# A change to a kernel

A Trainium2 kernel in raw Bass. Each change is traced through the code before it is run; then its result is given, and at the end why.

## The inputs

From the reference program:

~~~python
kernel_name = 'mk_macaron_d1_jaxref_r4_582f08'
_drawn_inputs = setup_inputs
def setup_inputs(seed: int=0):
    np.random.seed(seed)
    _w = jnp.asarray
    def _L0_attn_setup():
        import jax, jax.numpy as jnp
        import numpy as np
        B, S, HID = (2, 512, 256)
        H, DH = (16, 64)
        RAMP = 32
        NEG = -1000000000.0
        def _split_heads(x):
            b, s, _ = x.shape
            return x.reshape(b, s, H, DH).transpose(0, 2, 1, 3)
        key = jax.random.key(seed)
        ks = jax.random.split(key, 6)
        sc = 1.0 / np.sqrt(HID)
        return {'query': jax.random.normal(ks[0], (B, S, HID), dtype=jnp.float32), 'Wq': jax.random.normal(ks[1], (HID, H * DH), dtype=jnp.float32) * sc, 'Wk': jax.random.normal(ks[2], (HID, H * DH), dtype=jnp.float32) * sc, 'Wv': jax.random.normal(ks[3], (HID, H * DH), dtype=jnp.float32) * sc, 'Wo': jax.random.normal(ks[4], (H * DH, HID), dtype=jnp.float32) * sc, 'span_val': jax.random.uniform(ks[5], (1, H, 1, 1), dtype=jnp.float32, minval=0.0, maxval=0.2)}
    _L0_attn_in = _L0_attn_setup()
    def _L0_ffn_setup():
        import jax, jax.numpy as jnp
        import numpy as np
        BLOCK = 16
        _GRID = jnp.array([0.0, 0.5, 1.0, 1.5, 2.0, 3.0, 4.0, 6.0], dtype=jnp.float32)
        _MID = jnp.array([0.25, 0.75, 1.25, 1.75, 2.5, 3.5, 5.0], dtype=jnp.float32)
        def fp4_quant_dequant(x):
            shape = x.shape
            xb = x.reshape(shape[:-1] + (shape[-1] // BLOCK, BLOCK))
            scale = jnp.max(jnp.abs(xb), axis=-1, keepdims=True) / 6.0
            scale = jnp.maximum(scale, jnp.float32(1e-12))
            xn = xb / scale
            idx = jnp.searchsorted(_MID, jnp.abs(xn))
            q = _GRID[idx] * jnp.sign(xn) * scale
            return q.reshape(shape)
        def fp4_linear(x, w):
            xq = fp4_quant_dequant(x)
            wq = fp4_quant_dequant(w)
            return jnp.einsum('bsk,nk->bsn', xq, wq)
        key = jax.random.key(seed)
        k1, k2, k3, k4 = jax.random.split(key, 4)
        H, I = (256, 704)
        x = jax.random.normal(k1, (4, 1024, H), dtype=jnp.float32)
        w_gate = jax.random.normal(k2, (I, H), dtype=jnp.float32) * 0.02
        w_up = jax.random.normal(k3, (I, H), dtype=jnp.float32) * 0.02
        w_down = jax.random.normal(k4, (H, I), dtype=jnp.float32) * 0.02
        return {'x': x, 'w_gate': w_gate, 'w_up': w_up, 'w_down': w_down}
    _L0_ffn_in = _L0_ffn_setup()
    _d = {'L0_attn_query': _L0_attn_in['query'], 'L0_attn_Wq': _L0_attn_in['Wq'], 'L0_attn_Wk': _L0_attn_in['Wk'], 'L0_attn_Wv': _L0_attn_in['Wv'], 'L0_attn_Wo': _L0_attn_in['Wo'], 'L0_attn_span_val': _L0_attn_in['span_val'], 'L0_ffn_w_gate': _L0_ffn_in['w_gate'], 'L0_ffn_w_up': _L0_ffn_in['w_up'], 'L0_ffn_w_down': _L0_ffn_in['w_down']}
    _x0 = _d['L0_attn_query']
    _d['L0_attn_query'] = jax.random.normal(jax.random.fold_in(jax.random.key(seed), 1), (8, 1024, 256), dtype=_x0.dtype)
    del _x0
    return _d
def setup_inputs(seed=0):
    import zlib
    import numpy as np
    out = dict(_drawn_inputs(seed))
    spreads = {}
    factors = {'L0_attn_span_val': 24.762}
    for name, (base, spread) in spreads.items():
        noise = np.random.default_rng([zlib.crc32(name.encode()), seed]).standard_normal(out[name].shape)
        drawn = base * np.exp(spread * noise) if base else spread * noise
        out[name] = jnp.asarray(drawn.astype(out[name].dtype))
    for name, factor in factors.items():
        out[name] = (out[name] * factor).astype(out[name].dtype)
    return out
~~~

## The kernel

This version passes the check below. Parts that the changes do not touch are left out, as marked.

~~~python
import math
from contextlib import ExitStack
import concourse.bass as bass
from concourse import mybir
F32 = mybir.dt.float32
F32R = mybir.dt.float32r
BF16 = mybir.dt.bfloat16
F16 = mybir.dt.float16
I32 = mybir.dt.int32
ALU = mybir.AluOpType
ACT = mybir.ActivationFunctionType
AX = mybir.AxisListType
WIDTH = {F32: 4, F32R: 4, I32: 4, BF16: 2, F16: 2}
P = 128
BATCH, SEQ, HID = 8, 1024, 256
HEADS, DH = 16, 64
# ... lines 17 to 19 left out
KT = HID // P
# ... lines 21 to 25 left out
UNROLL = 4
# ... lines 27 to 32 left out
PAIRS = HEADS // 2
TWINS = PAIRS // 2
QT = SEQ // P
# ... lines 36 to 47 left out
class Map:
    def __init__(self, nc, tag, at):
        self.nc, self.tag, self.at = nc, tag, at
    def __call__(self, name, shape, dt=F32):
        t = self.nc.alloc_sbuf_tensor_at(f"{self.tag}_{name}", shape, dt, offset=self.at)
        self.at += -(-math.prod(shape[1:]) * WIDTH[dt] // 32) * 32
        return t
def blocks_of(ap):
    return ap.rearrange("p (b e) -> p b e", e=QB)
def per_block(scale, n):
# ... lines 58 to 64 stand in the diff
NB = WIDE // QB
def at(hooks, place):
# ... lines 67 to 74 left out
def ffn_pass(nc, block, sem, sb, tag, src, dst, dram, wgt, reload, tail):
    with ExitStack() as ctx:
# ... lines 77 to 85 left out
        unit = sb("unit", [P, WIDE])
# ... lines 87 to 90 left out
        scale = sb("scale", [P, 2, NB])
# ... lines 92 to 94 left out
        xT = [sb(f"xT_{part}", [P, 2, KT, W2 // KT], F32R) for part in ("hi", "lo")]
# ... lines 96 to 98 left out
        hT = [sb(f"hT_{part}", [P, 2, IT, P], F32R) for part in ("hi", "lo")]
# ... lines 100 to 109 left out
        rows = lambda dram_ap, m: dram_ap.rearrange("(m p j) k -> m p (j k)", p=P, j=2)[m]
# ... lines 111 to 129 left out
        def _(sp):
# ... lines 131 to 134 left out
            def store(m, k):
                sp.wait_ge(sem("residual_done"), m + 1)
                sp.dma_start(rows(dst, m), x_out[:, k, :]).then_inc(sem(f"stored{k}"), 16)
# ... lines 138 to 140 left out
                        sp.dma_start(wgt[name][part][:].bitcast(F32), dram[name][part]).then_inc(sem("weights"), 16)
            def keep_weights(n):
                name, part, quarter = ("gu", "down")[n // 8], n // 4 % 2, n % 4
                have = wgt[name][part][:].bitcast(F32).rearrange("p a b -> p (a b)")
                cols = slice(quarter * have.shape[1] // 4, (quarter + 1) * have.shape[1] // 4)
                sp.dma_start(dram[name][part].rearrange("p a b -> p (a b)")[:, cols], have[:, cols]).then_inc(sem("weights"), 16)
# ... lines 147 to 152 left out
            at(before, "rows")
            for k in range(UNROLL):
                load_res(k, k)
            def body(i, k, r):
# ... lines 157 to 163 stand in the diff
                    store(done, (k + 1) % UNROLL)
                    if has(done + UNROLL):
                        load_res(done + UNROLL, (k + 1) % UNROLL)
            over_macros(sp, body, before)
            at(before, "end")
            for m in range(LAST - 2 * UNROLL + 2, MACROS):
# ... lines 170 to 176 stand in the diff
            at(before, START)
            nc.vector.memset(h_q[:, :, :, INNER:], 0.0).then_inc(sem("pad_zeroed"), 1)
            nc.vector.memset(power[:], -0.5).then_inc(sem("power"), 1)
            nc.vector.memset(zero[:], 0.0).then_inc(sem("power"), 1)
            def row_stats(m, k, turn):
                x = x_rows[:, k, :]
                dve.wait_ge(sem(f"x_loaded{k}"), turn * 16 + 16)
                for j in range(2):
                    nc.vector.bn_stats(stats[:, j, :], x[:, j * HID:(j + 1) * HID]).then_inc(sem("stats"), 1)
# ... lines 186 to 192 left out
                dve.wait_ge(sem("xT_hi"), m + 1)
                nc.vector.tensor_tensor(xT[1][:, par].rearrange("p k n -> p (k n)"), xT_ps[:],
                                        xT[0][:, par].rearrange("p k n -> p (k n)").bitcast(F32), ALU.subtract).then_inc(sem("xT_lo"), 1)
# ... lines 196 to 198 left out
                    dve.wait_ge(sem("unit"), m + AHEAD_X)
# ... lines 200 to 215 left out
                nc.vector.tensor_scalar(scale[:, par, blk], amax[:, blk], SIXTH, MIN_SCALE, ALU.mult, ALU.max).then_inc(sem("scale"), 1)
# ... lines 217 to 220 left out
                                        ALU.mult).then_inc(sem("unit"), 1)
            def to_codes(i):
                a, b = set_cols(i)
                dve.wait_ge(sem("coarse"), i + AHEAD_X + 1)
                nc.vector.scalar_tensor_tensor(out=total[:, a:b], in0=coarse[:, a:b], scalar=ROUND, in1=unit[:, a:b],
                                               op0=ALU.max, op1=ALU.subtract).then_inc(sem("total"), 1)
                if has(i - 1):
                    dve.wait_ge(sem("h_q"), 2 * i)
                if has(i + AHEAD_X - 1):
                    dve.wait_ge(sem("x_q"), i + AHEAD_X)
                dve.wait_ge(sem("total"), i + AHEAD_X + 1)
                nc.vector.scalar_tensor_tensor(out=code[:, a:b], in0=coarse[:, a:b], scalar=ROUND, in1=total[:, a:b],
                                               op0=ALU.max, op1=ALU.subtract).then_inc(sem("code"), 1)
# ... lines 234 to 267 left out
        def _(pool):
# ... lines 269 to 283 left out
                pool.wait_ge(sem("scale"), m + 1)
                if has(m - 1):
                    pool.wait_ge(sem("x_turned"), m)
# ... lines 287 to 290 left out
                pool.wait_ge(sem("scale"), m + AHEAD_X + 1)
# ... lines 292 to 306 left out
        def _(act):
# ... lines 308 to 313 left out
                act.wait_ge(sem("unit"), i + AHEAD_X + 1)
                nc.scalar.activation(coarse[:, a:b], unit[:, a:b], ACT.Abs, scale=2.0 ** 22).then_inc(sem("coarse"), 1)
            def out_rows(m, par):
                act.wait_ge(sem("x_turned"), m + 1)
                if has(m - 2):
                    act.wait_ge(sem("up_done"), 2 * m - 2)
                nc.scalar.activation(xT[0][:, par].rearrange("p k n -> p (k n)"), xT_ps[:], ACT.Copy).then_inc(sem("xT_hi"), 1)
# ... lines 321 to 326 left out
            def row_norm(m, k):
                act.wait_ge(sem("rstd"), m + 1)
                if has(m - 1):
                    act.wait_ge(sem("unit"), m)
# ... lines 331 to 334 left out
                for j in range(2):
                    nc.scalar.activation(raw[:, XCOL + j * HID:XCOL + (j + 1) * HID], raw[:, XCOL + j * HID:XCOL + (j + 1) * HID], ACT.Copy,
                                         scale=rstd[:, k % 2, j:j + 1]).then_inc(sem("xn"), 1)
# ... lines 338 to 368 left out
        def _(pe):
# ... lines 370 to 374 left out
                    pe.wait_ge(sem("xT_lo"), m)
                for n, (kt, j) in enumerate((kt, j) for kt in range(KT) for j in range(2)):
                    last = turn(xT_ps[:, n * P:(n + 1) * P], x_q[:, j * HID + kt * P:j * HID + (kt + 1) * P], n == 0, False)
                last.then_inc(sem("x_turned"), 1)
# ... lines 379 to 401 left out
                    pe.wait_ge(sem("xT_lo"), m + 1)
                    if reload and isinstance(m, int) and m == 0:
                        pe.wait_ge(sem("weights"), 64)
# ... lines 405 to 449 left out
            at(before, "weights")
            pe.wait_ge(sem("pad_zeroed"), 1)
            over_macros(pe, body, before)
NEG = -1e9
# ... lines 454 to 459 stand in the diff
VPART = (VCOLS, VHI)
CHUNK = 512
GROUP = CHUNK // P
ORDER = (7, 0, 5, 1, 6, 3, 4, 2)
UNITS = [(a, j) for a in range(2) for j in ORDER]
GROUPS = [(n, k0, min(GROUP, j + 1 - k0)) for n, (a, j) in enumerate(UNITS) for k0 in range(0, j + 1, GROUP)]
# ... lines 466 to 470 left out
NU, NG = len(UNITS), len(GROUPS)
# ... lines 472 to 474 left out
NO = NU // OSET
EBUF = 6
# ... lines 477 to 486 stand in the diff
    return r == PAIRS - 2 and b < BATCH - 1
def pair_steps(before, after, fresh, values, rows=False):
    q, k, v, turn_o, wo, turn_x = ([(kind, c, dg) for c in range(n)] for kind, n, dg in (
        ("q", 2, 1), ("k", 2, 1), ("v", 4, 1), ("o_turn", 2, -1), ("wo", 4, -1), ("x_turn", 4, 1)))
# ... lines 491 to 502 left out
    for n in range(NU):
        more = n + 2 < NU or after
        unit = ((n + 2) % NU, (n + 2) // NU)
        if more:
            steps.append(("scores",) + unit)
        for i in [i for i, (m, _, _) in enumerate(GROUPS) if m == n]:
            first = GROUPS[i][1] == 0
# ... lines 510 to 541 left out
OUT_PIECES = [("o_turn", 0), ("o_turn", 1), ("wo", 0), ("wo", 1), ("wo", 2), ("wo", 3)]
PIECES = ("x_turn", "q", "k", "v", "o_turn", "wo")
# ... lines 544 to 549 stand in the diff
    i, q = PA_CHUNKS[c]
    return 4 if i < 3 and q % 2 == 0 else 2
def kept_count(c):
    return 16 * sum(stores_of(d) for d in range(c % PA_SLOTS, c + 1, PA_SLOTS))
# ... lines 554 to 562 stand in the diff
    wide = IT * HID
    rows_of = t["h_q"][:].rearrange("p a b n -> p (a b n)")
    raw = [rows_of[:, 0:wide], rows_of[:, wide:2 * wide], t["x_out"][:].rearrange("p a n -> p (a n)")[:, 0:KT * INNER]]
    width = [wide, wide, KT * INNER]
    unit, total, code, coarse, scale = (t[n] for n in ("unit", "total", "code", "coarse", "scale"))
# ... lines 568 to 574 stand in the diff
    groups = [(g, k) for g in range(3) for k in range(KT)]
    def target(part, g, k):
        if g < 2:
            return wgt["gu"][part][:, k, g * INNER:(g + 1) * INNER]
# ... lines 579 to 581 left out
    def chunk(c):
        i, q = PA_CHUNKS[c]
        return rest[i][:, q * CHUNK:(q + 1) * CHUNK]
    def sync(sp):
        def first_loads():
            sp.dma_start(span[:], args["span"].rearrange("a h b c -> (a b c) h").broadcast_to([P, HEADS])).then_inc(sem("span"), 16)
            for g, name in enumerate(("gate", "up")):
                full = args[name][0:(IT - 1) * P, :].rearrange("(t p) k -> p t k", p=P)
                sp.dma_start(raw[g][:, :(IT - 1) * HID].rearrange("p (t k) -> p t k", k=HID), full).then_inc(sem(f"raw{g}"), 16)
                sp.dma_start(raw[g][0:INNER - (IT - 1) * P, (IT - 1) * HID:], args[name][(IT - 1) * P:, :]).then_inc(sem(f"raw{g}"), 16)
            sp.dma_start(raw[2].rearrange("p (t k) -> p t k", k=INNER),
                         args["down"].rearrange("(t p) k -> p t k", p=P)).then_inc(sem("raw2"), 16)
        def other_loads():
            for i in PA_ORDER:
                sp.dma_start(rest[i][:].rearrange("p (t n) -> p t n", t=KT if i < 3 else PAIRS),
                             args[names[i]].rearrange("(t p) n -> p t n", p=P)).then_inc(sem(f"rest{i}"), 16)
        def store(c):
            i, q = PA_CHUNKS[c]
            kt, at_half = q // 2, q % 2
# ... lines 601 to 607 stand in the diff
                    if at_half == 0:
                        sp.dma_start(dram["qk"][PAIRS:, :, i, part, kt, :].rearrange("r p c -> p r c"),
                                     cols[:, :2 * P].rearrange("p (r c) -> p r c", c=P)).then_inc(kept, 16)
                elif i == 2:
                    sp.dma_start(dram["wv"][at_half * 2:at_half * 2 + 2, :, part, kt, :].rearrange("r p c -> p r c"),
                                 cols.rearrange("p (r c) -> p r c", c=2 * P)).then_inc(kept, 16)
                    if at_half == 0:
                        sp.dma_start(dram["wv"][TWINS, :, part, kt, :], cols[:, :2 * P]).then_inc(kept, 16)
# ... lines 616 to 630 stand in the diff
        def first_sequence():
            all_stored()
            for k in range(UNROLL):
# ... lines 634 to 649 stand in the diff
                pool.wait_ge(sem("code"), g + 1)
                pool.wait_ge(sem("scale"), g + 1)
                for r in range(1 if g < 2 else KT):
                    n = width[g] if g < 2 else INNER
                    last = nc.gpsimd.tensor_tensor(blocks_of(wq[g][:, r * IPAD:r * IPAD + n]), blocks_of(code[:, r * n:(r + 1) * n]),
                                                   per_block(scale[:, parity[g], r * n // QB:(r + 1) * n // QB], n // QB), ALU.mult)
                    last.then_inc(sem("wq"), 1)
        def positions():
            nc.gpsimd.iota(index[:], [[P, QT]], base=0, channel_multiplier=1).then_inc(sem("index"), 1)
        def split(c):
# ... lines 660 to 675 stand in the diff
                nc.vector.memset(raw[g][64:P, (IT - 1) * HID:], 0.0).then_inc(sem("zeroed"), 1)
            nc.vector.memset(wq[2][:].rearrange("p (k n) -> p k n", n=IPAD)[:, :, INNER:], 0.0).then_inc(sem("zeroed"), 1)
        def largest(g):
# ... lines 679 to 681 left out
            nc.vector.tensor_reduce(amax[:, :nb], blocks_of(raw[g]), AX.X, ALU.max, apply_absolute_value=True).then_inc(sem("amax"), 1)
# ... lines 683 to 686 left out
            nc.vector.tensor_scalar(scale[:, parity[g], :nb], amax[:, :nb], SIXTH, MIN_SCALE, ALU.mult, ALU.max).then_inc(sem("scale"), 1)
# ... lines 688 to 690 left out
            nc.vector.tensor_tensor(blocks_of(unit[:, :width[g]]), blocks_of(raw[g]), per_block(recip[:, :nb], nb), ALU.mult).then_inc(sem("unit"), 1)
        def to_codes(g):
            w = width[g]
            dve.wait_ge(sem("coarse"), g + 1)
            nc.vector.scalar_tensor_tensor(out=total[:, :w], in0=coarse[:, :w], scalar=ROUND, in1=unit[:, :w],
                                           op0=ALU.max, op1=ALU.subtract).then_inc(sem("total"), 1)
            dve.wait_ge(sem("total"), g + 1)
            if g:
                dve.wait_ge(sem("wq"), g)
            nc.vector.scalar_tensor_tensor(out=code[:, :w], in0=coarse[:, :w], scalar=ROUND, in1=total[:, :w],
                                           op0=ALU.max, op1=ALU.subtract).then_inc(sem("code"), 1)
        def first_two():
# ... lines 703 to 706 left out
            dve.wait_ge(sem("unit"), 1)
# ... lines 708 to 711 left out
            dve.wait_ge(sem("unit"), 2)
        def scaled(count):
            dve.wait_ge(sem("wq"), count)
        def third():
            largest(2)
# ... lines 717 to 740 stand in the diff
            nc.vector.tensor_copy(at[:], index[:]).then_inc(sem("place"), 1)
            link(nc.vector.tensor_scalar(span_cols[:], span[:], float(SEQ), None, ALU.mult))
            dve.wait_ge(sem("place"), 1)
            link(nc.vector.tensor_tensor(mask[:], span_cols[:].unsqueeze(1).broadcast_to([P, QT, HEADS]),
                                         at[:].unsqueeze(2).broadcast_to([P, QT, HEADS]), ALU.add))
            link(nc.vector.tensor_scalar(mask[:], mask[:], 1.0 / SPAN_RAMP, 0.0, ALU.mult, ALU.max))
            link(nc.vector.tensor_scalar(keep["mask"][:], mask[:], 1.0, None, ALU.min))
            link(nc.vector.tensor_copy(keep["mask_hi"][:], keep["mask"][:]))
            link(nc.vector.tensor_tensor(keep["mask_lo"][:], keep["mask"][:], keep["mask_hi"][:], ALU.subtract))
        def first_norm():
# ... lines 751 to 759 left out
            nc.vector.tensor_scalar(x_var[:], x_moments[:, :, 1], LN_EPS, None, ALU.add).then_inc(sem("x_var"), 1)
            dve.wait_ge(sem("x_rstd"), 1)
# ... lines 762 to 768 stand in the diff
            pe.wait_ge(sem("wq"), g + 1 if g < 2 else 4)
            for r in range(IT):
                at_col = r * HID + k * P if g < 2 else k * IPAD + r * P
# ... lines 772 to 774 left out
        def rest(n):
# ... lines 776 to 781 left out
        def first_two():
# ... lines 783 to 787 left out
            pe.wait_ge(sem("split"), 2)
# ... lines 789 to 792 left out
            pe.wait_ge(sem("split"), 4)
        def fifth():
            pe.wait_ge(sem("split"), 5)
# ... lines 796 to 798 left out
            pe.wait_ge(sem("split"), 6)
        return {"weights": first_two, -1: ready, (1, "upped"): lambda: turn(4), (1, "gated"): lambda: rest(4), (1, "turned"): fifth, (1, "end"): sixth}
    def scalar(act):
        def coarsen(g):
            act.wait_ge(sem("unit"), g + 1)
# ... lines 804 to 810 left out
        def low(n):
            g, k = groups[n]
            act.wait_ge(sem("wide_rest"), n + 1)
            nc.scalar.activation(target(1, g, k), source(n, g), ACT.Copy).then_inc(sem("split"), 1)
# ... lines 815 to 819 left out
        def first_two():
            coarsen(0)
            coarsen(1)
            both(0)
# ... lines 824 to 862 stand in the diff
        var_eps, power, rstd = (sb(n, [P, QT]) for n in ("var_eps", "power", "rstd"))
        neg_max = sb("neg_max", [P, 4])
        twin_mask = sb("twin_mask", [P, QT, 4])
        o_raw = sb("o_raw", [P, NU, VCOLS])
# ... lines 867 to 875 stand in the diff
        side_ps = pb("side_ps", [P, CHUNK])
# ... lines 877 to 879 left out
        def over_pairs(eng, start, pair):
            start()
            for b in range(BATCH):
                first, last = b == 0, b == BATCH - 1
# ... lines 884 to 887 left out
                pair(b, PAIRS - 1, 1, True, not last, not last, None)
# ... lines 889 to 907 stand in the diff
                load_acc(0)
# ... lines 909 to 913 left out
            def store_acc(b, count):
                sp.wait_ge(sem("wo_added"), count * (4 * TWINS) + AHEAD["wo_added"])
                sp.dma_start(seq_rows(dst, b), acc[:]).then_inc(sem("stored"), 16)
            def pair(b, r, par, before, after, fresh, twin):
# ... lines 918 to 925 left out
                if par == 0:
# ... lines 927 to 933 stand in the diff
                    sp.wait_ge(sem("stored"), b * 16)
                    load_acc(b)
            def rest_free():
                sp.wait_ge(sem("k_done"), 2 * BATCH * PAIRS)
                sp.wait_ge(sem("v_done"), 2 * BATCH * PAIRS)
                sp.wait_ge(sem("w_qk0"), 16 * (BATCH * PAIRS // 2 + 1))
                sp.wait_ge(sem("w_qk1"), 16 * (BATCH * PAIRS // 2))
                sp.wait_ge(sem("w_v"), 32 * (BATCH * TWINS + 1))
                for par in range(2):
                    sp.wait_ge(sem(f"q_placed{par}"), 64 * (BATCH * PAIRS // 2))
# ... lines 944 to 950 left out
        def _(pool):
# ... lines 952 to 954 left out
            nc.gpsimd.affine_select(out=ident[:], in_=ident[:], compare_op=ALU.not_equal, fill=1.0, base=0,
# ... lines 956 to 961 stand in the diff
            pool.wait_ge(sem("power"), 1)
# ... lines 963 to 966 left out
            def masks(g, r):
# ... lines 968 to 970 left out
                nc.gpsimd.tensor_copy(twin_mask[:], keep["mask"][:, :, bass.ds(r * 2, 4)]).then_inc(sem("twin_mask"), 2)
            def values(g, r, par):
# ... lines 973 to 977 left out
                for c in range(2):
                    pool.wait_ge(sem("v_masked"), 2 * g + (2 * c + 2 - 2 * par))
                    pool.sem_inc(sem("passed_pool"), 1)
                    rows = slice(c * (QT // 2), (c + 1) * (QT // 2))
# ... lines 982 to 1012 left out
        def _(pe):
# ... lines 1014 to 1025 left out
                    pe.wait_ge(sem("w_v"), g * 16 + 32)
# ... lines 1027 to 1049 left out
                    last.then_inc(sem("x_turned"), 1)
# ... lines 1051 to 1061 left out
                    pe.wait_ge(sem("w_out"), gp * 8 + 8)
# ... lines 1063 to 1112 left out
                        pe.wait_ge(sem("xT_lo"), 4)
# ... lines 1114 to 1118 left out
                pe.wait_ge(sem("wo_added"), g * 2 - (2 if par else 4) + AHEAD["wo_added"])
# ... lines 1120 to 1144 left out
        def _(act):
            def copy_side(out, done, count, signal, scale=1.0, bank=side_ps):
                act.wait_ge(sem(done), count)
                nc.scalar.activation(out, bank[:], ACT.Copy, scale=scale).then_inc(sem(signal), 1)
# ... lines 1149 to 1160 stand in the diff
                nc.scalar.activation(e_rows[:, n % 4, :w], e_rows[:, n % 4, :w], ACT.Exp, bias=neg_max[:, n % 4:n % 4 + 1],
                                     scale=-1.0).then_inc(sem("exp_done"), 1)
            def turn_hi(i, g):
# ... lines 1164 to 1166 left out
                nc.scalar.activation(eT[0][:, i % EBUF, :count * P], t_ps[i % TBUF][:, :count * P], ACT.Copy, scale=PSCALE).then_inc(sem("eT_hi"), 1)
# ... lines 1168 to 1200 left out
            tail["scalar"] = {-1: outputs}
        @block.vector
# ... lines 1203 to 1215 stand in the diff
                    dve.wait_ge(sem("v_cols"), 2 * g + AHEAD["v_cols"])
                    tiles = slice(2 * c, 2 * c + 2)
                    nc.vector.tensor_tensor(v_masked[:, tiles].rearrange("p t a d -> p (t a) d"), bank[:].rearrange("p (r d) -> p r d", d=DH),
                                            twin_mask[:, tiles].rearrange("p t a -> p (t a)").unsqueeze(2).broadcast_to([P, 8, DH]),
                                            ALU.mult).then_inc(sem("v_masked"), 1)
                elif kind == "o_turn":
                    o = [oT[s][:, par_p, c * GROUP:(c + 1) * GROUP].rearrange("p j n -> p (j n)") for s in range(2)]
# ... lines 1223 to 1240 stand in the diff
                dve.wait_ge(sem("eT_hi"), g * NG + (i + 1))
                nc.vector.scalar_tensor_tensor(out=eT[1][:, i % EBUF, :count * P], in0=t_ps[i % TBUF][:, :count * P], scalar=PSCALE,
                                               in1=eT[0][:, i % EBUF, :count * P], op0=ALU.mult, op1=ALU.subtract).then_inc(sem("eT_lo"), 1)
            def normalise(step, g, par):
                if step == 0:
                    dve.wait_ge(sem("o_sum"), g + (1 + AHEAD["o_sum"]))
                    nc.vector.scalar_tensor_tensor(out=den[:], in0=o_sum[:, :, DH + 1], scalar=SUM_EPS, in1=o_sum[:, :, DH],
                                                   op0=ALU.mult, op1=ALU.add).then_inc(sem("den"), 1)
# ... lines 1249 to 1276 left out
            def pair(b, r, par, before, after, fresh, twin):
                g = b * PAIRS + r
                for kind, i, dg in pair_steps(before, after, turns_rows(b, r), par == 1, starts_rows(b, r)):
# ... lines 1280 to 1289 left out
                    elif kind.endswith("_lo"):
                        if kind == "wo_lo" and i == 0:
                            dve.wait_ge(sem("acc_loaded"), b * 16 + (0 if isinstance(r, int) and r == 0 else 16))
                        piece(kind[:-3], i, g + 1, g - 1, 1 - par)
            def sums():
                for step in range(2):
                    normalise(step, BATCH * PAIRS - 1, 1)
            def outputs(*pieces):
                for n in pieces:
# ... lines 1299 to 1305 stand in the diff
            tail["vector"] = {-2: sums, -1: lambda: outputs(0, 1), 0: lambda: outputs(2, 3, 4, 5)}
    return tail
def ffn_buffers(sb):
    return {"gu": [sb(f"w_gu_{part}", [P, KT, 2 * INNER], F32R) for part in ("hi", "lo")],
            "down": [sb(f"w_down_{part}", [P, IT, HID], F32R) for part in ("hi", "lo")]}
def macaron(nc, args, out):
    dram = {
# ... lines 1313 to 1322 stand in the diff
    with ExitStack() as ctx:
        keep = {
# ... lines 1325 to 1339 stand in the diff
        at_sem, sem = Sems(nc, ctx, "at"), Sems(nc, ctx, "ffn2")
        block = ctx.enter_context(nc.Block())
        tail = attention(nc, block, at_sem, at_sb, rows[0], rows[1], dram, keep, given)
        sb = Map(nc, "ffn2", nc.sbuf_base)
        ffn_pass(nc, block, sem, sb, "ffn2", rows[1], y, dram, ffn_buffers(sb), True, tail)
# ... lines 1345 to 1361 left out
~~~

## The check

Each version is built for the chip and then run in the instruction-level simulator with its race detector on. The run must end, and the outputs must be finite and agree with the reference within bounds. A version can fail by a data race, a semaphore race, a deadlock, NaN or inf, wrong values, a read of memory that it has not written, or a refusal by the build. The simulator fills memory that was never written with NaN and refuses most reads of bytes that still belong to an earlier tile.

## Change 1, to the kernel above

~~~diff
--- before.py
+++ after.py
@@ -58,7 +58,7 @@
     return scale.unsqueeze(2).broadcast_to([scale.shape[0], n, QB])
 AHEAD_X = 3
 FIRST, LAST = -4, MACROS + 3
-HEAD = 5 * UNROLL
+HEAD = 6 * UNROLL
 START = "start"
 WIDE = 2 * INNER + 2 * HID
 XCOL = 2 * INNER
@@ -157,7 +157,7 @@
                 if has(i) and has(i + UNROLL):
                     sp.wait_ge(sem("xn"), 2 * i + 2)
                     load_rows(i + UNROLL, k)
-                if isinstance(i, int) and UNROLL <= i < HEAD and not reload:
+                if isinstance(i, int) and UNROLL <= i < UNROLL + 16 and not reload:
                     keep_weights(i - UNROLL)
                 done = i - 2 * UNROLL + 1
                 if has(done):
@@ -170,7 +170,7 @@
                 store(m, m % UNROLL)
             for k in range(UNROLL):
                 sp.wait_ge(sem(f"stored{k}"), 16 * (MACROS // UNROLL))
-            sp.wait_ge(sem("weights"), 64 if reload else 16 * (HEAD - UNROLL))
+            sp.wait_ge(sem("weights"), 64 if reload else 16 * 16)
         @block.vector
         def _(dve):
             before = hooks_of(tail, "vector", dve)
@@ -454,6 +454,8 @@
 SPAN_RAMP = 33.0
 SUM_EPS = 1e-8
 BIGGEST = 3.0e38
+XSCALE = 2.0 ** 10
+EARLY, LATE = 60 * 1024, 132 * 1024
 PSCALE = 2.0 ** 14
 VHI = DH + 2
 VCOLS = 2 * VHI
@@ -477,10 +479,7 @@
 TBUF = 3
 def score_chunks(j):
     w = P * (j + 1)
-    if w <= CHUNK:
-        return [(0, 0, max(w, 2 * P))]
-    first = CHUNK if w - CHUNK >= 2 * P else w - 2 * P
-    return [(CHUNK - first, 0, first), (CHUNK, first, w - first)]
+    return [(0, 0, w)] if w <= CHUNK else [(0, 0, CHUNK), (CHUNK, CHUNK, w - CHUNK)]
 def starts_rows(b, r):
     return isinstance(r, int) and r == 0 and not (isinstance(b, int) and b == BATCH - 1)
 def turns_rows(b, r):
@@ -544,6 +543,7 @@
 AHEAD = {"exp_done": 2, "max_done": 2, "eT_lo": TBUF, "value_done": NG + 1, "o_copied": OBUF, "wo_added": 5, "v_cols": 2, "turned": NG,
          "o_sum": 1}
 PA_ORDER = (0, 1, 2, 3)
+PA_FIRST = 6
 PA_CHUNKS = [(i, q) for i in PA_ORDER for q in range(4)]
 PA_SLOTS = 4
 def stores_of(c):
@@ -554,9 +554,9 @@
 def prepare(nc, sem, sb, args, dram, wgt, keep, given, src, t):
     names = ("wq", "wk", "wv", "wo")
     rest = [sb("raw_" + n, [P, 2048]) for n in names]
-    half = [[sb(f"{part}{s}", [P, CHUNK], F32R) for s in range(PA_SLOTS)] for part in ("hi", "lo")]
+    half = [[sb(f"{part}{s}", [P, CHUNK], F16) for s in range(PA_SLOTS)] for part in ("hi", "lo")]
     wq = [sb(f"q_{n}", [P, 2 * IPAD]) for n in ("gate", "up", "down")]
-    big, expo, flip, unscale = (sb(n, [P, 1]) for n in ("big", "expo", "flip", "unscale"))
+    big, expo, flip, unscale = (sb(n, [P, 4]) for n in ("big", "expo", "flip", "unscale"))
     span, span_cols = sb("span", [P, HEADS]), sb("span_cols", [P, HEADS])
     index, at = sb("index", [P, QT], I32), sb("place", [P, QT])
     mask = sb("mask", [P, QT, HEADS])
@@ -568,7 +568,7 @@
     amax, tied, recip = (t[n] for n in ("amax", "tied", "recip"))
     low, high, own = t["gu_ps"][:, 0:2].rearrange("p b n -> p (b n)"), t["gu_ps"][:, 2:4].rearrange("p b n -> p (b n)"), t["hT_ps"][:]
     banks = [low, high, own, high, own, own]
-    biggest_of = sb("biggest_of", [P, P])
+    biggest_of = sb("biggest_of", [P, P, 4])
     x_stats, x_moments = sb("x_stats", [P, QT, 6]), sb("x_moments", [P, QT, 2])
     x_var, x_power, x_rstd = (sb(n, [P, QT]) for n in ("x_var", "x_power", "x_rstd"))
     parity = (1, 0, 1)
@@ -601,7 +601,7 @@
             kept = sem(f"kept{c % PA_SLOTS}")
             sp.wait_ge(sem("lo"), c + 1)
             for part in range(2):
-                cols = half[part][c % PA_SLOTS][:].bitcast(F32)
+                cols = half[part][c % PA_SLOTS][:]
                 if i < 2:
                     sp.dma_start(dram["qk"][at_half * 4:at_half * 4 + 4, :, i, part, kt, :].rearrange("r p c -> p r c"),
                                  cols.rearrange("p (r c) -> p r c", c=P)).then_inc(kept, 16)
@@ -616,15 +616,15 @@
                 else:
                     sp.dma_start(dram["wo"][q, :, :, part, :], cols.rearrange("p (h n) -> p h n", h=2)).then_inc(kept, 16)
         def spread_largest():
-            sp.wait_ge(sem("big"), 1)
-            sp.dma_start(dram["big"].rearrange("a p -> p a"), big[:]).then_inc(sem("big_out"), 16)
+            sp.wait_ge(sem("big"), 4)
+            sp.dma_start(dram["big"].rearrange("(p a) -> p a", a=4), big[:]).then_inc(sem("big_out"), 16)
             sp.wait_ge(sem("big_out"), 16)
-            sp.dma_start(biggest_of[:], dram["big"].broadcast_to([P, P])).then_inc(sem("biggest"), 16)
+            sp.dma_start(biggest_of[:].rearrange("p n a -> p (n a)"), dram["big"].unsqueeze(0).broadcast_to([P, 4 * P])).then_inc(sem("biggest"), 16)
         def before_step(step):
             if step == 3:
                 spread_largest()
-            if step >= 2:
-                store(step - 2)
+            if step >= PA_FIRST + 2:
+                store(step - PA_FIRST - 2)
         def all_stored():
             for s in range(PA_SLOTS):
                 sp.wait_ge(sem(f"kept{s}"), kept_count(len(PA_CHUNKS) - PA_SLOTS + s))
@@ -634,16 +634,16 @@
                 sp.wait_ge(t["pass_sem"](f"stored{k}"), 16)
             sp.dma_start(given["x"][:], src.rearrange("(b j p) k -> b p j k", b=BATCH, p=P)[0]).then_inc(sem("x_first"), 16)
             for r in range(2):
-                sp.dma_start(given[f"w_qk{r}"][:].rearrange("p w s k c -> p (w s k c)").bitcast(F32),
+                sp.dma_start(given[f"w_qk{r}"][:].rearrange("p w s k c -> p (w s k c)"),
                              dram["qk"][r].rearrange("p w s k c -> p (w s k c)")).then_inc(sem("w_first"), 16)
             for part in range(2):
-                sp.dma_start(given["w_v"][:, part].rearrange("p k c -> p (k c)").bitcast(F32),
+                sp.dma_start(given["w_v"][:, part].rearrange("p k c -> p (k c)"),
                              dram["wv"][0, :, part].rearrange("p k c -> p (k c)")).then_inc(sem("w_first"), 16)
         def first_loaded():
             sp.wait_ge(sem("w_first"), 64)
             sp.wait_ge(sem("x_first"), 16)
         return {START: first_loads, "rows": other_loads, MACROS - UNROLL + 1: first_sequence, "end": first_loaded,
-                **{step: (lambda step=step: before_step(step)) for step in range(1, len(PA_CHUNKS) + 2)}}
+                **{step: (lambda step=step: before_step(step)) for step in range(1, PA_FIRST + len(PA_CHUNKS) + 2)}}
     def gpsimd(pool):
         def scaled(*which):
             for g in which:
@@ -660,16 +660,15 @@
             pool.wait_ge(sem("hi"), c + 1)
             if c >= PA_SLOTS:
                 pool.wait_ge(sem(f"kept{c % PA_SLOTS}"), kept_count(c - PA_SLOTS))
-            pool.wait_ge(t["pass_sem"]("unit"), c + 1 + AHEAD_X)
+            pool.wait_ge(t["pass_sem"]("unit"), c + PA_FIRST + 1 + AHEAD_X)
             hi, lo = half[0][c % PA_SLOTS], half[1][c % PA_SLOTS]
-            nc.gpsimd.tensor_tensor(lo[:], chunk(c), hi[:].bitcast(F32), ALU.subtract).then_inc(sem("lo"), 1)
+            nc.gpsimd.tensor_tensor(lo[:], chunk(c), hi[:], ALU.subtract).then_inc(sem("lo"), 1)
         def third():
             scaled(2)
-            split(0)
         def first_root():
             pool.wait_ge(sem("x_var"), 2)
             nc.gpsimd.tensor_tensor(x_rstd[:], x_var[:], x_power[:], ALU.pow).then_inc(sem("x_rstd"), 1)
-        return {LAST: first_root, START: positions, "weights": lambda: scaled(0), -3: lambda: scaled(1), 1: third, **{c + 1: (lambda c=c: split(c)) for c in range(1, len(PA_CHUNKS))}}
+        return {LAST: first_root, START: positions, "weights": lambda: scaled(0), -3: lambda: scaled(1), 1: third, **{c + PA_FIRST + 1: (lambda c=c: split(c)) for c in range(len(PA_CHUNKS))}}
     def vector(dve):
         def zero_rest():
             for g in range(2):
@@ -717,24 +716,33 @@
             to_units(2)
             to_codes(2)
         def third_out():
-            largest_v()
+            largest_of(0)
+            largest_of(1)
             scaled(4)
         n = [0]
         def link(ins):
             n[0] += 1
             ins.then_inc(sem("dve_step"), 1)
             dve.wait_ge(sem("dve_step"), n[0])
-        def largest_v():
-            dve.wait_ge(sem("rest2"), 16)
-            nc.vector.tensor_reduce(big[:], rest[2][:], AX.X, ALU.max, apply_absolute_value=True).then_inc(sem("big"), 1)
+        def largest_of(i):
+            dve.wait_ge(sem(f"rest{i}"), 16)
+            nc.vector.tensor_reduce(big[:, i:i + 1], rest[i][:], AX.X, ALU.max, apply_absolute_value=True).then_inc(sem("big"), 1)
+        def other_largest():
+            largest_of(2)
+            largest_of(3)
         def powers():
             dve.wait_ge(sem("biggest"), 16)
-            link(nc.vector.tensor_reduce(big[:], biggest_of[:], AX.X, ALU.max))
-            link(nc.vector.tensor_scalar(big[:], big[:], 1e-30, None, ALU.max))
+            link(nc.vector.tensor_reduce(big[:], biggest_of[:].rearrange("p n a -> p a n"), AX.X, ALU.max))
+            link(nc.vector.tensor_scalar(big[:, 0:2], big[:, 0:2], 1e-9, None, ALU.max))
+            link(nc.vector.tensor_scalar(big[:, 2:4], big[:, 2:4], 1e-30, None, ALU.max))
             link(nc.vector.tensor_scalar(expo[:].bitcast(I32), big[:].bitcast(I32), EXP_MASK, None, ALU.bitwise_and))
             link(nc.vector.tensor_scalar(flip[:].bitcast(I32), expo[:].bitcast(I32), EXP_MASK, None, ALU.bitwise_xor))
             link(nc.vector.tensor_scalar(flip[:], flip[:], 32.0, None, ALU.mult))
-            nc.vector.tensor_scalar(unscale[:], expo[:], 1.0 / 64.0, None, ALU.mult).then_inc(sem("powers"), 1)
+            link(nc.vector.tensor_scalar(unscale[:], expo[:], 1.0 / 64.0, None, ALU.mult))
+            link(nc.vector.tensor_scalar(keep["mask"][:], keep["mask"][:], 1.0 / XSCALE, None, ALU.mult))
+            link(nc.vector.scalar_tensor_tensor(out=keep["s_scale"][:], in0=unscale[:, 0:1], scalar=1.0 / DH, in1=unscale[:, 1:2], op0=ALU.mult, op1=ALU.mult))
+            link(nc.vector.scalar_tensor_tensor(out=keep["s_raise"][:], in0=flip[:, 0:1], scalar=float(DH), in1=flip[:, 1:2], op0=ALU.mult, op1=ALU.mult))
+            nc.vector.tensor_tensor(keep["o_scale"][:], unscale[:, 2:3], unscale[:, 3:4], ALU.mult).then_inc(sem("powers"), 1)
         def masks():
             dve.wait_ge(sem("span"), 16)
             dve.wait_ge(sem("index"), 1)
@@ -762,7 +770,7 @@
             for j in range(QT):
                 nc.vector.tensor_scalar(xn[:, j, :], x[:, j, :], x_moments[:, j, 0:1], x_rstd[:, j:j + 1],
                                         ALU.subtract, ALU.mult).then_inc(sem("xn_first"), 1)
-        return {START: first_two, LAST: first_norm, -3: lambda: to_codes(1), -2: lambda: scaled(2), (0, "rows out"): third, 1: third_out, 6: powers}
+        return {START: first_two, LAST: first_norm, -3: lambda: to_codes(1), -2: lambda: scaled(2), (0, "rows out"): third, 1: third_out, 2: other_largest, 6: powers}
     def tensor(pe):
         def turn(n):
             (g, k), bank = groups[n], banks[n]
@@ -824,39 +832,40 @@
         def hi_of(c):
             i, q = PA_CHUNKS[c]
             act.wait_ge(sem(f"rest{i}"), 16)
-            if i >= 2:
-                act.wait_ge(sem("powers"), 1)
-                nc.scalar.activation(chunk(c), chunk(c), ACT.Copy, scale=(flip if i == 2 else unscale)[:, 0:1]).then_inc(sem("even"), 1)
-                act.wait_ge(sem("even"), c - 7)
+            act.wait_ge(sem("powers"), 1)
+            nc.scalar.activation(chunk(c), chunk(c), ACT.Copy, scale=flip[:, i:i + 1]).then_inc(sem("even"), 1)
+            act.wait_ge(sem("even"), c + 1)
             if c >= PA_SLOTS:
                 act.wait_ge(sem(f"kept{c % PA_SLOTS}"), kept_count(c - PA_SLOTS))
             nc.scalar.activation(half[0][c % PA_SLOTS][:], chunk(c), ACT.Copy).then_inc(sem("hi"), 1)
         def third():
             coarsen(2)
-            hi_of(0)
         def fourth():
             high(4)
-            hi_of(1)
         def fifth():
             low(4)
             high(5)
         return {"weights": first_two, -1: lambda: both(2), (0, "normed"): third, (1, "normed"): fourth, (1, "gated"): fifth, (1, "end"): lambda: low(5),
-                **{(c, "normed"): (lambda c=c: hi_of(c)) for c in range(2, len(PA_CHUNKS))}}
+                **{(c + PA_FIRST, "normed"): (lambda c=c: hi_of(c)) for c in range(len(PA_CHUNKS))}}
     return {"sync": sync, "gpsimd": gpsimd, "vector": vector, "tensor": tensor, "scalar": scalar}
 def attention(nc, block, sem, sb, src, dst, dram, keep, given):
     tail = {}
     with ExitStack() as ctx:
         pb = lambda name, shape, dt=F32: ctx.enter_context(nc.psum_tensor("at_" + name, shape, dt))
+        base = nc.sbuf_base
         x, xn, w_v = (given[n] for n in ("x", "xn", "w_v"))
         w_qk = [given[f"w_qk{i}"] for i in range(2)]
-        xT = [sb(f"xT_{part}", [P, KT, SEQ], F32R) for part in ("hi", "lo")]
-        side = {n: [sb(f"{n}_{part}", [P, SEQ], F32R) for part in ("hi", "lo")] for n in "qk"}
-        q_st, kh_st, kl_st = ([[sb(f"{n}{i}{a}", [P, SEQ], F32R) for a in range(2)] for i in range(2)] for n in ("q_st", "kh_st", "kl_st"))
+        xT = [sb(f"xT_{part}", [P, KT, SEQ], F16) for part in ("hi", "lo")]
+        side = {n: [sb(f"{n}_{part}", [P, SEQ], F16) for part in ("hi", "lo")] for n in "qk"}
+        sb.at = base + EARLY
+        q_st, kh_st, kl_st = ([[sb(f"{n}{i}{a}", [P, SEQ], F16) for a in range(2)] for i in range(2)] for n in ("q_st", "kh_st", "kl_st"))
         e_rows = sb("e_rows", [P, 4, SEQ])
+        strip = sb("strip", [P, SEQ])
         v_masked = sb("v_masked", [P, QT, 4, DH])
+        sb.at = base + LATE
         v_cols = [sb(f"v_cols{i}", [P, QT, 2, VCOLS], F16) for i in range(2)]
         eT = [sb(f"eT_{part}", [P, EBUF, CHUNK], F16) for part in ("hi", "lo")]
-        w_out = sb("w_out", [P, 2, 2, HID], F32R)
+        w_out = sb("w_out", [P, 2, 2, HID], F16)
         acc = sb("acc", [P, QT, HID])
         stats = sb("stats", [P, QT, 6])
         moments = sb("moments", [P, QT, 2])
@@ -867,9 +876,8 @@
         o_sum = sb("o_sum", [P, NU, VHI])
         den, rden = (sb(n, [P, NU]) for n in ("den", "rden"))
         o_norm = sb("o_norm", [P, QT, 2, DH])
-        oT = [sb(f"oT_{part}", [P, 2, QT, P], F32R) for part in ("hi", "lo")]
+        oT = [sb(f"oT_{part}", [P, 2, QT, P], F16) for part in ("hi", "lo")]
         ident = sb("ident", [P, P])
-        strip = sb("strip", [P, SEQ])
         s_ps = [pb("s_ps0", [P, 2 * CHUNK]), pb("s_ps1", [P, CHUNK])]
         t_ps = [pb(f"t_ps{i}", [P, CHUNK]) for i in range(TBUF)]
         o_ps = [pb(f"o_ps{i}", [P, CHUNK]) for i in range(OBUF)]
@@ -889,19 +897,19 @@
         @block.sync
         def _(sp):
             def load_qk(r, par):
-                sp.dma_start(w_qk[par][:].rearrange("p w s k c -> p (w s k c)").bitcast(F32),
+                sp.dma_start(w_qk[par][:].rearrange("p w s k c -> p (w s k c)"),
                              dram["qk"][r].rearrange("p w s k c -> p (w s k c)")).then_inc(sem(f"w_qk{par}"), 16)
             def load_v(twin):
                 for part in range(2):
-                    sp.dma_start(w_v[:, part].rearrange("p k c -> p (k c)").bitcast(F32),
+                    sp.dma_start(w_v[:, part].rearrange("p k c -> p (k c)"),
                                  dram["wv"][twin, :, part].rearrange("p k c -> p (k c)")).then_inc(sem("w_v"), 16)
             def place(g, par):
                 for n, tiles in (("q", [(q_st, 0, 0), (q_st, 1, 1)]), ("k", [(kh_st, 0, 0), (kh_st, 0, 1), (kl_st, 1, 0), (kl_st, 1, 1)])):
                     sp.wait_ge(sem(f"{n}_lo"), 2 * g + 2)
                     for st, part, half in tiles:
                         for a in range(2):
-                            sp.dma_start(st[par][a][half * DH:(half + 1) * DH, :].bitcast(F32),
-                                         side[n][part][a * DH:(a + 1) * DH, :].bitcast(F32)).then_inc(sem(f"{n}_placed{par}"), 16)
+                            sp.dma_start(st[par][a][half * DH:(half + 1) * DH, :],
+                                         side[n][part][a * DH:(a + 1) * DH, :]).then_inc(sem(f"{n}_placed{par}"), 16)
             def start():
                 for name, count in (("x_loaded", 16), ("w_qk0", 16), ("w_qk1", 16), ("w_v", 32)):
                     sp.sem_inc(sem(name), count)
@@ -927,7 +935,7 @@
                     sp.wait_ge(sem("v_masked"), g * 2 + 4)
                     load_v(twin)
                     sp.wait_ge(sem("wo_added"), g * 2 + AHEAD["wo_added"])
-                    sp.dma_start(w_out[:].rearrange("p h s n -> p (h s n)").bitcast(F32),
+                    sp.dma_start(w_out[:].rearrange("p h s n -> p (h s n)"),
                                  dram["wo"][twin - 1].rearrange("p h s n -> p (h s n)")).then_inc(sem("w_out"), 16)
                 if isinstance(r, int) and r == 0 and before:
                     store_acc(b - 1, b)
@@ -956,6 +964,8 @@
                                     pattern=[[-1, P]], channel_multiplier=1).then_inc(sem("consts"), 1)
             nc.gpsimd.affine_select(out=strip[:, SEQ - P:], in_=strip[:, SEQ - P:], compare_op=ALU.is_ge, fill=-NEG, base=0,
                                     pattern=[[-1, P]], channel_multiplier=1).then_inc(sem("masked"), 1)
+            pool.wait_ge(sem("masked"), 1)
+            nc.gpsimd.tensor_scalar(strip[:, SEQ - P:], strip[:, SEQ - P:], keep["s_raise"][:, 0:1], None, ALU.mult).then_inc(sem("masked"), 1)
             for vc in v_cols:
                 nc.gpsimd.memset(vc[:, :, :, DH + 1], 1.0).then_inc(sem("v_ones"), 1)
                 nc.gpsimd.memset(vc[:, :, :, VCOLS - 1], 0.0).then_inc(sem("v_ones"), 1)
@@ -1149,12 +1159,12 @@
             def piece(kind, c, g, gp, par_p=1, bank=side_ps):
                 cols = slice(c * CHUNK, (c + 1) * CHUNK)
                 if kind in ("q", "k"):
-                    copy_side(side[kind][0][:, cols], f"{kind}_done", 2 * g + (c + 1), f"{kind}_hi", -1.0 / DH if kind == "q" else 1.0, bank)
+                    copy_side(side[kind][0][:, cols], f"{kind}_done", 2 * g + (c + 1), f"{kind}_hi", (-1.0 if kind == "q" else 1.0) / XSCALE, bank)
                 elif kind == "o_turn":
                     act.wait_ge(sem("wo_added"), 2 * gp - (2 if par_p else 0) + AHEAD["wo_added"])
                     copy_side(oT[0][:, par_p, c * GROUP:(c + 1) * GROUP].rearrange("p j n -> p (j n)"), "o_turned", 2 * gp + (c + 1), "oT_hi", 1.0, bank)
                 elif kind == "x_turn":
-                    copy_side(xT[0][:, c // 2, (c % 2) * CHUNK:(c % 2 + 1) * CHUNK], "x_turned", g + (c + 1), "xT_hi", 1.0, bank)
+                    copy_side(xT[0][:, c // 2, (c % 2) * CHUNK:(c % 2 + 1) * CHUNK], "x_turned", g + (c + 1), "xT_hi", XSCALE, bank)
             def exp(n, g, par):
                 w = P * (UNITS[n][1] + 1)
                 act.wait_ge(sem("max_done"), g * NU + (n + 1 + AHEAD["max_done"]))
@@ -1203,13 +1213,13 @@
         def _(dve):
             def split_side(out, hi, ready, count, signal, scale=1.0, bank=side_ps):
                 dve.wait_ge(sem(ready), count)
-                nc.vector.scalar_tensor_tensor(out=out, in0=bank[:], scalar=scale, in1=hi.bitcast(F32),
+                nc.vector.scalar_tensor_tensor(out=out, in0=bank[:], scalar=scale, in1=hi,
                                                op0=ALU.mult, op1=ALU.subtract).then_inc(sem(signal), 1)
             def piece(kind, c, g, gp, par_p=1, bank=side_ps):
                 cols = slice(c * CHUNK, (c + 1) * CHUNK)
                 if kind in ("q", "k"):
                     hi, lo = side[kind]
-                    split_side(lo[:, cols], hi[:, cols], f"{kind}_hi", 2 * g + (c + 1), f"{kind}_lo", -1.0 / DH if kind == "q" else 1.0, bank)
+                    split_side(lo[:, cols], hi[:, cols], f"{kind}_hi", 2 * g + (c + 1), f"{kind}_lo", (-1.0 if kind == "q" else 1.0) / XSCALE, bank)
                 elif kind == "v":
                     dve.wait_ge(sem("v_done"), 2 * g + (c + 1))
                     dve.wait_ge(sem("twin_mask"), g + 2)
@@ -1223,18 +1233,19 @@
                     split_side(o[1], o[0], "oT_hi", 2 * gp + (c + 1), "oT_lo", 1.0, bank)
                 elif kind == "x_turn":
                     out = [xT[s][:, c // 2, (c % 2) * CHUNK:(c % 2 + 1) * CHUNK] for s in range(2)]
-                    split_side(out[1], out[0], "xT_hi", g + (c + 1), "xT_lo", 1.0, bank)
+                    split_side(out[1], out[0], "xT_hi", g + (c + 1), "xT_lo", XSCALE, bank)
                 elif kind == "wo":
                     dve.wait_ge(sem("wo_done"), 2 * gp - 2 + (c + 1))
                     rows = acc[:, 2 * c:2 * c + 2, :].rearrange("p j k -> p (j k)")
-                    nc.vector.tensor_tensor(rows, bank[:], rows, ALU.add).then_inc(sem("wo_added"), 1)
+                    nc.vector.scalar_tensor_tensor(out=rows, in0=bank[:], scalar=keep["o_scale"][:, 0:1], in1=rows,
+                                                   op0=ALU.mult, op1=ALU.add).then_inc(sem("wo_added"), 1)
             def row_max(n, g):
                 a, j = UNITS[n]
                 col = score_chunks(j)[0][0]
                 w = P * (j + 1)
                 dve.wait_ge(sem("scores_done"), g * NU + (n + 1))
                 dve.wait_ge(sem("turned"), g * NG + (LAST_GROUP[(n - 4) % NU] + 1 + (n - 4) // NU * NG + AHEAD["turned"]))
-                nc.vector.tensor_tensor_reduce(e_rows[:, n % 4, :w], s_ps[n % 2][:, col:col + w], strip[:, SEQ - w:], 1.0, BIGGEST,
+                nc.vector.tensor_tensor_reduce(e_rows[:, n % 4, :w], s_ps[n % 2][:, col:col + w], strip[:, SEQ - w:], keep["s_scale"][:, 0:1], BIGGEST,
                                                ALU.add, ALU.min, neg_max[:, n % 4:n % 4 + 1]).then_inc(sem("max_done"), 1)
             def turn_lo(i, g):
                 n, k0, count = GROUPS[i]
@@ -1299,7 +1310,7 @@
                     kind, c = OUT_PIECES[n]
                     piece(kind, c, None, BATCH * PAIRS - 1, 1, end_ps[n % 3])
             nc.vector.memset(power[:], -0.5).then_inc(sem("power"), 1)
-            dve.wait_ge(sem("masked"), 1)
+            dve.wait_ge(sem("masked"), 2)
             for name in ("eT_lo", "wo_added", "max_done"):
                 dve.sem_inc(sem(name), AHEAD[name])
             over_pairs(dve, start, pair)
@@ -1313,10 +1324,10 @@
         "gu": [nc.dram_tensor(f"gu_{part}", (P, KT, 2 * INNER), F32, kind="Internal").ap() for part in ("hi", "lo")],
         "down": [nc.dram_tensor(f"down_{part}", (P, IT, HID), F32, kind="Internal").ap() for part in ("hi", "lo")],
     }
-    dram["big"] = nc.dram_tensor("biggest_v", (1, P), F32, kind="Internal").ap()
-    dram["qk"] = nc.dram_tensor("w_qk_split", (PAIRS + 2, P, 2, 2, KT, P), F32, kind="Internal").ap()
-    dram["wv"] = nc.dram_tensor("w_v_split", (TWINS + 1, P, 2, KT, 2 * P), F32, kind="Internal").ap()
-    dram["wo"] = nc.dram_tensor("w_out_split", (TWINS, P, 2, 2, HID), F32, kind="Internal").ap()
+    dram["big"] = nc.dram_tensor("biggest", (4 * P,), F32, kind="Internal").ap()
+    dram["qk"] = nc.dram_tensor("w_qk_split", (PAIRS + 2, P, 2, 2, KT, P), F16, kind="Internal").ap()
+    dram["wv"] = nc.dram_tensor("w_v_split", (TWINS + 1, P, 2, KT, 2 * P), F16, kind="Internal").ap()
+    dram["wo"] = nc.dram_tensor("w_out_split", (TWINS, P, 2, 2, HID), F16, kind="Internal").ap()
     rows = [nc.dram_tensor(f"rows{i}", (TOKENS, HID), F32, kind="Internal").ap() for i in range(2)]
     x = args["x"].rearrange("b s k -> (b s) k")
     y = out.rearrange("b s k -> (b s) k")
@@ -1325,15 +1336,18 @@
             "mask": ctx.enter_context(nc.sbuf_tensor("keep_mask", [P, QT, HEADS], F32)),
             "mask_hi": ctx.enter_context(nc.sbuf_tensor("keep_mask_hi", [P, QT, HEADS], F16)),
             "mask_lo": ctx.enter_context(nc.sbuf_tensor("keep_mask_lo", [P, QT, HEADS], F16)),
+            "s_scale": ctx.enter_context(nc.sbuf_tensor("keep_s_scale", [P, 1], F32)),
+            "s_raise": ctx.enter_context(nc.sbuf_tensor("keep_s_raise", [P, 1], F32)),
+            "o_scale": ctx.enter_context(nc.sbuf_tensor("keep_o_scale", [P, 1], F32)),
         }
         at_sb = Map(nc, "at", nc.sbuf_base)
         given = {n: at_sb(n, [P, QT, HID]) for n in ("x", "xn")}
-        given.update({f"w_qk{i}": at_sb(f"w_qk{i}", [P, 2, 2, KT, P], F32R) for i in range(2)})
-        given["w_v"] = at_sb("w_v", [P, 2, KT, 2 * P], F32R)
+        given.update({f"w_qk{i}": at_sb(f"w_qk{i}", [P, 2, 2, KT, P], F16) for i in range(2)})
+        given["w_v"] = at_sb("w_v", [P, 2, KT, 2 * P], F16)
         with ExitStack() as first:
             sem, prep_sem = Sems(nc, first, "ffn1"), Sems(nc, first, "prep")
             below = Map(nc, "prep", nc.sbuf_base)
-            sb = Map(nc, "ffn1", nc.sbuf_base + 70 * 1024)
+            sb = Map(nc, "ffn1", nc.sbuf_base + 67 * 1024)
             wgt = ffn_buffers(sb)
             ffn_pass(nc, first.enter_context(nc.Block()), sem, sb, "ffn1", x, rows[0], dram, wgt, False,
                      lambda t: prepare(nc, prep_sem, below, args, dram, wgt, keep, given, rows[0], t))
~~~

### Trace

1. The hunks, in the diff's order.
   - `HEAD` 5 to 6 times `UNROLL`; `keep_weights` bounded to i in 4..19; the final `weights` wait becomes 16*16.
   - New constants `XSCALE`, `EARLY`, `LATE`; `score_chunks` reshaped; `PA_FIRST = 6`.
   - `prepare`: `half` in F16, `big`/`expo`/`flip`/`unscale` [P, 4], `biggest_of` [P, P, 4].
   - Stores lose their bitcast; `big` goes out with 4 columns; steps shift by `PA_FIRST`.
   - Pool `split`, vector `largest_of` and `powers`, scalar `hi_of` shift and rescale.
   - `attention`: F16 tiles, `sb.at` set by hand, `strip` moved and scaled by `s_raise`.
   - Scales in `piece`, `row_max`, `wo`; `masked` wait becomes 2.
   - DRAM tensors in F16, three `keep` tensors, ffn1 base 70 to 67 KiB.

2. `HEAD`. The old count is `HEAD - UNROLL` = 20 - 4 = 16 stores. The new bound i in 4..19 gives n = 0..15, again 16 stores, and 16*16 = 256. HEAD = 24 makes i < 24 static. The last preparation hook on sync is step 6+16+1 = 23, inside the head; scalar's last is c+6 = 21, Pool's is 22. All are under 24. MACROS is 8192/256 = 32, so the late hooks at 29 and on stay in the end part. The unrolled middle is 24 up to some end, a multiple of 4 as before.

3. The `big` chain. `largest_of(0)` and `(1)` run at vector step 1, and `(2)`, `(3)` at step 2. Each adds 1 to `big`, total 4. Sync at step 3 waits for 4, stores to `(p a)` with a=4, waits 16, then loads all 512 values per partition. `biggest_of[p, n, a]` matches n*4 + a. Vector `powers` at step 6 waits for `biggest` 16, then overwrites `big`. The store that reads `big` completed before the load was issued, so that write is ordered. Does dve wait at step 2 on something later? `rest3` is loaded by `other_loads` in "rows", before the body, so it arrives.

4. `powers` runs before any in-place scaling? `hi_of(0)` runs at step 6 "normed" and waits for `powers` 1. The four reductions precede that through `big`. Each `link` waits its own count, so each read of a previous result is ordered. The last instruction reads `unscale[:, 2:3]`, linked already, and raises `powers`. `masks()` writes `keep["mask"]` and also uses `n[0]`; does it run before `powers`? Vector's `first_two` and its neighbours are partly left out; `mask_hi`, `mask_lo` are taken from the unscaled mask in `masks`, and the vector's queue with `link` keeps order if `masks` comes first. The returned table names `third_out` and `first_two` around it, and `masks` must be called in the left out lines; nothing printed after step 6 calls it, save `first_norm`, partly printed.

5. Powers of two. `expo` = 2^k, bits E<<23. XOR with EXP_MASK gives 255-E, value 2^(128-k)... as 2^(255-E-127) = 2^(1-k). Times 32 gives 2^(6-k). `unscale` = 2^(k-6). Their product is 1. A weight below 2^(k+1) becomes below 2^7 = 128, fine for F16. With `big` near 1e-9 as floor, `flip[0]*flip[1]` is about 2^72, times 64 times 1e9 is finite. With ordinary weights near 0.3, k = -2, flip = 256, `s_raise` = 64*65536 = 4.2e6, and strip value 1e9*4.2e6 is finite.

6. Value scales. xT is scaled by 2^10: normalised x peaks near 5, giving 5120, inside F16. The q product: x*1024 * Wq*256, divided by XSCALE, leaves q*256. q is about 1 to 5, as Wq is std 1/16 over 256 terms, so 256*5 = 1280, and F16 holds it up to 65504. Its low part is near 2^-11 of that and normal enough. Scores are then -q k * 2^16; `s_scale` = 2^-16/64 gives -qk/64. The old form put -1/DH in q, the same value. Strip is added after the scale or before? The operation is (in0 op0 in1) scaled, or in0 scaled then added. `s_raise` is the inverse of `s_scale`, so the author's form is (in0 + strip) * scale = score + 1e9. The diff's operand order `1.0` then becomes `s_scale`, a scale of the sum, consistent. The other strip contents away from the masked block are zeros, so they need no scaling.

7. V. The masked v is (x*1024 * Wv*flip2) * mask/1024, so v*flip2. Flip 256 with v near 5 gives 1280, and cols in F16 fit. The denominators use `mask_hi` and `mask_lo`, unscaled, and stay right. oT is o*flip2, in F16, fine. Then Wo*flip3; `o_scale` = unscale2*unscale3 removes both. Does Pool's `twin_mask` copy take `keep["mask"]` scaled? Yes, the copy runs in the second block.

8. The strip's second write. Pool waits `masked` 1 then multiplies in place and raises to 2; dve waits 2. `affine_select` before it raised only after the memset wait in left out lines. `tensor_scalar` on Pool with an SBUF [P, 1] operand is legal. dve's `masked` 2 has no other incrementer.

9. F16 matmuls and transposes. q_st, kh_st, xT, w_qk are all F16; v_cols and eT were F16 already. oT and w_out are both F16. Mixed operand pairs? In the wo matmul both are F16. The x turn reads `xn` with `ident`, both F32, untouched. `score_chunks` for j = 4 gives w = 640: (0,0,512),(512,512,128). Row max for w > 512 reads from col 0, contiguous. But `s_ps1` is [P, CHUNK], one bank, while `s_ps0` is two.

10. Does unit parity keep wide rows off `s_ps[1]`? ORDER = 7,0,5,1,6,3,4,2: odd positions hold j = 0,1,3,2, widths at most 512. Closed. For j = 0 the old code computed 256 columns to keep F32R speed; the new writes 128 and the reader takes 128. The bank is then written by a start matmul of 128 columns. Closed.

11. Space. `given`: x and xn 16 KiB, w_qk 2*2*2*2*128*... = 1024 elements, 2 KiB each in F16, 4 KiB, w_v 1024... P,2,2,256 = 1024 elements, 2 KiB. That is 22 KiB. Then xT 2*2*1024*2 = 8 KiB and sides 4*2 = 8 KiB, to 38 KiB from `at`'s base. `base = nc.sbuf_base` counts from the keep end, as `Map` does not shift it by its own allocations, if `alloc_sbuf_tensor_at` leaves it alone. EARLY 60 KiB: stacks 12*2 = 24, e_rows 16, strip 4, v_masked 8: 52 KiB, to 112, below LATE 132. From LATE: v_cols 2*8*2*132*2 = 8448 B; eT 2*6*512*2 = 12 KiB; w_out 2 KiB; acc 8 KiB; o_raw 16*132*4 = 8448 B; o_sum 4224; o_norm 4 KiB; oT 2*2*8*128*2 = 8 KiB; ident 0.5. Roughly 57 KiB, to about 190, in bounds.

12. Why the gaps? The attention block's last steps overlap ffn2 through `tail`: ffn2 starts at `nc.sbuf_base` with weights. `ffn_buffers`: gu 2 * 2*1408*4 = 22528 B, down 2 * 6*256*4 = 12288 B, 34816 B = 34 KiB... per part gu 11264 each, so 22528, and down 12288. ffn2's weights load only after `rest_free`; its following buffers raw, unit (1920*4 = 7.5 KiB each), x tiles must miss live tail tiles: acc, oT, w_out, o_norm, all above LATE. ffn2's total: h_q, xT 2*2*256*4=... 4 KiB a part, hT 12 KiB, x_out 8 KiB, x_rows 8 KiB, reaching possibly above 132 KiB.

13. ffn1's size: it started at 70 KiB and fit to about 208, so about 130 to 138 KiB at most. LATE = 132 KiB is where ffn2 ends if sized at or under 132. In the other direction, prep's region: rest 32 KiB, half 8*1 = 8, wq 2*IPAD 1536*4... IPAD 768 gives 6 KiB each, 18, biggest_of 2, x_stats small, mask 0.5: about 61.5 KiB, under 67 KiB. But `given` shares this region: x 0..8, xn 8..16, w_qk 16..20, w_v 20..22 overlie raw_wq, raw_wk and raw_wv (0..24). `given["x"]` is loaded after `all_stored`, the reads of `chunk` being over. x_stats and later are past 22 KiB. Closed.

14. Does attention's early area touch late ffn1 data? Blocks are separate; the first ends before. Attention's EARLY tiles up to 112 against ffn2's early-written tiles: sync waits `rest_free` for k, v and placements, while e_rows, v_masked and strip at 84 to 112 may be live in the tail only through `sums`, which use o_raw and o_sum above LATE. The last exps read e_rows, yet pair finishes before the tail on each engine; PE transposes of e_rows finish before the outputs. ffn2's first writes by sync are x_rows, whose guard is in left out lines.

15. Slot recycling. `hi_of(c)` for c ≥ 4 waits `kept` of c-4, stored at sync step c-4+8 = c+4, before scalar step c+6. Pool's `unit` wait c+6+1+3 at its step c+7 matches. `even` now counts every chunk, c+1. No cycle shows.

16. Weighing. The riskiest access is ffn2's early writes against attention tiles still live under the new offsets; LATE clears the tail tiles, though parts are unprinted. The F16 range and scaling algebra agree. The forecast is a pass, with some doubt on the unseen overlap lines.

Verdict before the run: it passes the check (chance of passing: 69 in 100).

### Result

The version was refused by the build.

~~~text
AssertionError: SBUF tensor at_x_49 offset=17604 not aligned to 32
  line 1373, in kernel: macaron(nc, args, out)
  line 1344, in macaron: given = {n: at_sb(n, [P, QT, HID]) for n in ("x", "xn")}
  line 52, in __call__: t = self.nc.alloc_sbuf_tensor_at(f"{self.tag}_{name}", shape, dt, offset=self.at)
~~~

## Trying a fix

The build refuses `at_x` at offset 17604, which is 550 * 32 + 4. It is the first tile of `at_sb`, so 17604 is `nc.sbuf_base` after the `keep` tensors. `Map` rounds tile sizes, not its start. The three masks take 512 + 256 + 256 bytes, all multiples of 32, so the old base was aligned. The change appends three [P, 1] F32 tensors of 4 bytes each. The number fits starts rounded to 32 and an end left unrounded: 17536, 17568, 17600, then 17604. Every later base must again be a multiple of 32: `below`, ffn1, `base + EARLY`, `base + LATE` and ffn2 take the same value. Placing the small tensors before the masks mends all of them at once, as `mask_lo` then ends the group; rounding only `at_sb` would not.

~~~diff
--- before.py
+++ after.py
@@ -1334,10 +1334,10 @@
     with ExitStack() as ctx:
         keep = {
+            "s_scale": ctx.enter_context(nc.sbuf_tensor("keep_s_scale", [P, 1], F32)),
+            "s_raise": ctx.enter_context(nc.sbuf_tensor("keep_s_raise", [P, 1], F32)),
+            "o_scale": ctx.enter_context(nc.sbuf_tensor("keep_o_scale", [P, 1], F32)),
             "mask": ctx.enter_context(nc.sbuf_tensor("keep_mask", [P, QT, HEADS], F32)),
             "mask_hi": ctx.enter_context(nc.sbuf_tensor("keep_mask_hi", [P, QT, HEADS], F16)),
             "mask_lo": ctx.enter_context(nc.sbuf_tensor("keep_mask_lo", [P, QT, HEADS], F16)),
-            "s_scale": ctx.enter_context(nc.sbuf_tensor("keep_s_scale", [P, 1], F32)),
-            "s_raise": ctx.enter_context(nc.sbuf_tensor("keep_s_raise", [P, 1], F32)),
-            "o_scale": ctx.enter_context(nc.sbuf_tensor("keep_o_scale", [P, 1], F32)),
         }
         at_sb = Map(nc, "at", nc.sbuf_base)
~~~

With starts rounded to 32, the three small tensors take 96 bytes from 16512 and the masks 1024 more, so the base becomes 17632, or 551 * 32. EARLY, LATE and 67 KiB keep that alignment. The base rises by 28 bytes, which the attention map, ending near 209888, can bear. The refusal came before any instruction ran, so overlaps of ffn2 with the tail, the order of `masks` and the scale operand of `tensor_tensor_reduce` remain untried. Chance of passing: 68 in 100.

The patched version passed the check.

The pass bears out rounded starts and an unrounded end: with plain packing the reordered group would end at 17604 again. The patch cures the fault, adds no waits and gives up nothing of the change, though the alignment now rests on the last `keep` tensor having a size that is a multiple of 32 bytes, as each of the masks has. Rounding the start in `Map.__init__` is another place, but `base` in `attention` would need it too. The patched version was not run on a chip.

## Why change 1 failed

The rule that decides the case is that an SBUF tensor's offset must be a multiple of 32; it comes from the message. `Map.__call__` places each tensor at `self.at` and rounds only the size that it adds, so a map is aligned only if its first offset is. Before the change the last `keep` tensor ended on such a boundary, and that alone protected the maps.

On a chip. The build refuses this version, so no program exists and nothing reaches a chip.

The trace in hindsight. Step 11 used `base = nc.sbuf_base` "from the keep end" and summed sizes in KiB, but never asked whether that end was still a multiple of 32. Step 1 reduced the addition to "three `keep` tensors", without their `[P, 1]` shapes or 4-byte size, and no later step returned to their allocation. Set beside the printed `// 32) * 32` in `Map`, those shapes called for a check of the start.

Step 11 also writes the `w_qk` element count with one factor of 2 too many: `[P, 2, 2, KT, P]` gives 2 * 2 * 2 * 128 = 1024. The 2 KiB it states is right.

Step 6 states that the rest of `strip` is zero, which no printed line shows. Neither of these decided the case.

To carry over. When a change adds, resizes or reorders tensors ahead of a hand-made allocator that starts at `nc.sbuf_base`, compute the new base in bytes modulo 32, since the allocator may round only its increments and not its start.
